# A change to a kernel

A Trainium2 kernel in raw Bass. Each change is traced through the code before it is run; then its result is given, and at the end why.

## The inputs

The reference program's inputs, by name, type and shape:

~~~text
L0_attn_x: float32 [2, 4096, 512]
L0_attn_wq: float32 [512, 512]
L0_attn_wk: float32 [512, 512]
L0_attn_wv: float32 [512, 512]
L0_attn_wo: float32 [512, 512]
L0_attn_wg1: float32 [512, 128]
L0_attn_wg2: float32 [128, 512]
L0_attn_norm_w: float32 [512]
L0_ffn_W_r: float32 [512, 512]
L0_ffn_W_k: float32 [512, 512]
L0_ffn_W_v: float32 [512, 512]
L0_ffn_mu_r: float32 [512]
L0_ffn_mu_k: float32 [512]
L0_c: float32 [2, 512]
L0_wmod: float32 [512, 3072]
~~~

## The kernel

This version passes the check below. Parts that the changes do not touch are left out, as marked.

~~~python
import concourse.bass as bass
from concourse import mybir
from contextlib import ExitStack
F32 = mybir.dt.float32
F32R = mybir.dt.float32r
I32 = mybir.dt.int32
ALU = mybir.AluOpType
ACT = mybir.ActivationFunctionType
P = 128
B, T, E = 2, 4096, 512
H = 4
KT = E // P
TB = 256
NC = TB // P
NB = B * T // TB
# ... lines 16 to 23 stand in the diff
QSCALE = float(2 * P) ** -0.5
XS = 4
def adaln_kernel(nc, x, wq, wk, wv, wo, wg1, wg2, norm_w, W_r, W_k, W_v, mu_r, mu_k, c, wmod, out):
    xf = x.rearrange("b t e -> (b t) e")
    of = out.rearrange("b t e -> (b t) e")
    x2d = nc.dram_tensor("x2_scratch", (B * T, E), F32, kind="Internal").ap()
    def sb(ctx, name, shape, dt=F32):
        return ctx.enter_context(nc.sbuf_tensor(name, shape, dt))
    def sem(ctx, name):
        return ctx.enter_context(nc.semaphore(name))
    def wait(eng, s, value):
        if not isinstance(value, int) or value > 0:
            eng.wait_ge(s, value)
    with ExitStack() as top:
        bank = [top.enter_context(nc.psum_tensor(f"bank{n}", [P, 512], F32)) for n in range(6)]
        lvl2 = top.enter_context(nc.psum_tensor("lvl2", [P, 1024], F32))
        lbank = [lvl2[:, 0:512], lvl2[:, 512:1024]]
        ident = sb(top, "ident", [P, P])
        flags = sb(top, "flags", [P, NB + 1])
        mhalf = sb(top, "mhalf", [P, NC])
        scl = [sb(top, f"scl{n}", [P, NB, KT]) for n in range(2)]
        sft = [sb(top, f"sft{n}", [P, NB, KT]) for n in range(2)]
        gab = sb(top, "gab", [P, 2 * B, E])
        vec = sb(top, "vec", [P, (B + 3) * KT])
        ffn_raw = [sb(top, f"ffn_raw{n}", [P, KT, E]) for n in range(2)]
        w_in = sem(top, "w_in")
        x2_out = [sem(top, f"x2_out{n}") for n in range(2)]
        xs = sb(top, "xs", [P, XS, NC * E])
        xn = sb(top, "xn", [P, NC, E])
        ln1, ln2 = (ln_state(top, sb, sem, f"ln{n}", xs, xn) for n in (1, 2))
        attn = ExitStack()
# ... lines 55 to 61 stand in the diff
        ffn(nc, sb, sem, wait, locals())
def ln_state(ctx, sb, sem, name, xs, xn):
    return {
        "xs": xs, "xn": xn,
        "st": sb(ctx, f"{name}_st", [P, NC, 6]), "mv": sb(ctx, f"{name}_mv", [P, NC, 2]),
        "ve": sb(ctx, f"{name}_ve", [P, NC]), "rs": sb(ctx, f"{name}_rs", [P, NC]),
        "x_in": [sem(ctx, f"{name}_x_in{n}") for n in range(2)],
        "stat": sem(ctx, f"{name}_stat"), "var": sem(ctx, f"{name}_var"), "ve_ready": sem(ctx, f"{name}_ve_ready"),
        "rstd": sem(ctx, f"{name}_rstd"), "xn_ready": sem(ctx, f"{name}_xn_ready"),
# ... lines 71 to 75 left out
def chunk(ln, n, ch):
    return ln["xs"][:, slot(n), ch * E:(ch + 1) * E].rearrange("p a e -> p (a e)")
def ln_load(sp, ln, src, n, par):
    sp.dma_start(ln["xs"][:, slot(n), :].rearrange("p a (c e) -> p (a c) e", c=NC),
                 src[rows(n), :].rearrange("(c p) e -> p c e", p=P)).then_inc(ln["x_in"][par], 16)
def ln_stats(dve, ln, n, half, par):
    dve.wait_ge(ln["x_in"][par], 16 * (half + 1))
    for ch in range(NC):
        last = dve.bn_stats(ln["st"][:, ch, :], chunk(ln, n, ch))
    last.then_inc(ln["stat"], 1)
def ln_var(dve, ln, n):
    for ch in range(NC):
        last = dve.bn_aggr(ln["mv"][:, ch, :], ln["st"][:, ch, :])
# ... lines 89 to 91 left out
def ln_rstd(pool, ln, mhalf, n):
    pool.wait_ge(ln["ve_ready"], n + 1)
    pool.tensor_tensor(out=ln["rs"][:, :], in0=ln["ve"][:, :], in1=mhalf[:, :], op=ALU.pow).then_inc(ln["rstd"], 1)
def ln_apply(dve, ln, n):
    dve.wait_ge(ln["rstd"], n + 1)
    for ch in range(NC):
        last = dve.tensor_scalar(ln["xn"][:, ch, :], chunk(ln, n, ch), ln["mv"][:, ch, 0:1], ln["rs"][:, ch:ch + 1],
# ... lines 99 to 105 stand in the diff
    COLS = (1, 0, 4, 3)
    ORDER = (1, 0, 2, 5, 4, 3)
    with ExitStack() as ctx:
        mod_raw = [sb(ctx, f"mod_raw{n}", [P, KT, E]) for n in range(3)] + env["ffn_raw"]
        mod_raw.append(mod_raw[0])
        raw = {n: sb(ctx, f"raw_{n}", [P, KT, E]) for n in "qkvo"}
        raw["g1"] = sb(ctx, "raw_g1", [P, KT, P])
        raw["g2"] = sb(ctx, "raw_g2", [P, 1, E])
        vrows = sb(ctx, "vrows", [(B + 3) * KT, P])
        cT, nw = env["vec"][:, 0:B * KT], env["vec"][:, B * KT:(B + 1) * KT]
# ... lines 116 to 118 left out
        mean_sb = sb(ctx, "mean_sb", [P, 1, E])
# ... lines 120 to 124 left out
        maskf = sb(ctx, "maskf", [P, 5, 64])
        small_in, vec_turned, vec_sb = (sem(ctx, n) for n in ("small_in", "vec_turned", "vec_sb"))
        mod_in = [sem(ctx, f"mod_in{n}") for n in range(6)]
        raw_in = {n: sem(ctx, f"raw_in_{n}") for n in ("q", "k", "v", "o", "g1", "g2")}
        sig_ready, silu_ready, mod_ready, row_sb, cols_ready, gate_rows, gates_spread = (
            sem(ctx, n) for n in ("sig_ready", "silu_ready", "mod_ready", "row_sb", "cols_ready", "gate_rows", "gates_spread"))
        const_set, step_pool = sem(ctx, "const_set"), sem(ctx, "step_pool")
        mcopy, mag, hi_done, wo_scaled, mean_ready, mean_copied, wo_centred = (
            sem(ctx, n) for n in ("mcopy", "mag", "hi_done", "wo_scaled", "mean_ready", "mean_copied", "wo_centred"))
        order = ["q", "k", "o", "v", "g1", "g2"]
        def vector_load(eng, n, src):
            eng.dma_start(vrows[(B + n) * KT:(B + n + 1) * KT, :], src.rearrange("(k p) -> k p", p=P)).then_inc(small_in, 16)
        with nc.Block() as block:
# ... lines 138 to 188 left out
            def _(pool):
# ... lines 190 to 203 left out
                for n, m in enumerate(LEVELS[:5]):
                    nb = 64 // m
# ... lines 206 to 212 left out
            def _(dve):
# ... lines 214 to 222 left out
                def cols(n):
                    dve.wait_ge(cols_ready, n + 1)
                    half = mcol[:, 2 * n:2 * n + 2, :, :]
                    dve.tensor_copy(half.rearrange("p v k b -> p (v k b)"), lvl2[:, n * 2 * KT * B:(n + 1) * 2 * KT * B]).then_inc(mcopy, 1)
# ... lines 227 to 244 left out
                dve.tensor_tensor(out=raw["o"][:, :, :], in0=raw["o"][:, :, :],
                                  in1=mean_sb[:, :, :].to_broadcast([P, KT, E]), op=ALU.subtract).then_inc(wo_centred, 1)
                dve.wait_ge(row_sb, 4)
                for n, v in enumerate(GATES):
                    dve.scalar_tensor_tensor(out=gmag[:, n, :], in0=mrow[:, v, :], scalar=-1.0, in1=mrow[:, v, :],
                                             op0=ALU.mult, op1=ALU.max)
                    last = dve.tensor_scalar(gsgn[:, n, :], mrow[:, v, :], 0.0, 2.0, ALU.is_ge, ALU.mult)
# ... lines 252 to 254 left out
                dve.wait_ge(mag, 2)
                dve.scalar_tensor_tensor(out=gmag[:, :, :], in0=gsgn[:, :, :], scalar=-1.0, in1=gmag[:, :, :],
                                         op0=ALU.add, op1=ALU.mult).then_inc(gate_rows, 1)
                for n, name in enumerate(("v", "g1", "g2", "o"), 3):
# ... lines 259 to 265 stand in the diff
                pe.wait_ge(small_in, 64)
                n = (B + 3) * KT
                pe.transpose(bank[5][:, 0:n], vrows[:, :], ident[0:n, 0:n]).then_inc(vec_turned, 1)
                pe.wait_ge(silu_ready, 1)
                def mod_rows(n):
                    v = ORDER[n]
                    pe.wait_ge(mod_in[v], 16)
                    for k in range(KT):
                        last = pe.matmul(bank[n][0:B, :], csil[:, :, k], mod_raw[n][:, k, :], start=(k == 0), stop=(k == KT - 1))
                    last.then_inc(mod_ready, 1)
                def mod_cols(n):
                    pe.wait_ge(row_sb, 2 if n == 0 else 6)
                    wait(pe, mcopy, n)
# ... lines 279 to 283 left out
                def spread(n):
                    pe.wait_ge(row_sb, 4)
                    for b in range(B):
                        pe.matmul(bank[n * B + b][:, :], sel[:, b, :], gmag[:, n, :], start=True, stop=True).then_inc(gates_spread, 1)
# ... lines 288 to 291 left out
                for k in range(KT):
                    last = pe.matmul(lvl2[:, 512:1024], mean_m[:, :], raw["o"][:, k, :], start=(k == 0), stop=(k == KT - 1))
                last.then_inc(mean_ready, 1)
                for n in range(2, 5):
                    mod_rows(n)
                pe.wait_ge(gate_rows, 1)
                spread(0)
                mod_rows(5)
# ... lines 300 to 306 stand in the diff
    with ExitStack() as ctx:
        tick = sb(ctx, "tick", [P, 1])
# ... lines 309 to 324 stand in the diff
        y = sb(ctx, "y", [P, NC, E])
        sto = sb(ctx, "sto", [P, NC, 6])
        mvo = sb(ctx, "mvo", [P, NC, 2])
# ... lines 328 to 335 stand in the diff
        rstdo, h_lo, x2_sb = (sem(ctx, n) for n in ("rstdo", "h_lo", "x2_sb"))
        def run(eng, start, body):
            start()
            body(0, 0, True, True, False)
            body(0, 1, True, True, True)
            with eng.Fori(1, NB // 2 - 1) as half:
                body(half, 0, True, True, True)
# ... lines 343 to 353 stand in the diff
                def store(n, par):
                    wait(sp, x2_sb, 2 * (n + 1))
                    sp.dma_start(x2d[rows(n), :].rearrange("(c p) e -> p c e", p=P),
                                 xs[:, slot(n), :].rearrange("p a (c e) -> p (a c) e", c=NC)).then_inc(x_out[par], 16)
                def body(half, par, has_next, has_next2, has_prev):
                    n = 2 * half + par
                    if has_next2:
                        wait(sp, x_out[par], 16 * half)
                        sp.wait_ge(ln["stat"], n + 1)
                        ln_load(sp, ln, xf, n + 2, par)
                    if not has_next:
# ... lines 365 to 372 left out
            def _(pool):
                def carry(ticks):
                    wait(pool, ticked, ticks)
                    pool.tensor_tensor(out=tick[:, :], in0=mhalf[:, 0:1], in1=mhalf[:, 0:1], op=ALU.mult).then_inc(ticked, 1)
                def rstd_o(n):
                    pool.wait_ge(ve_o, n + 1)
                    pool.tensor_tensor(out=rso[:, :], in0=veo[:, :], in1=mhalf[:, :], op=ALU.pow).then_inc(rstdo, 1)
                def h_low(n):
                    wait(pool, h_hi, n + 1)
                    pool.tensor_tensor(out=hT[1][:, :, :], in0=hF[:, :, :], in1=hT[0][:, :, :].bitcast(F32),
                                       op=ALU.subtract).then_inc(h_lo, 1)
                def add(n, ch):
                    wait(pool, y_sb, 2 * n + ch + 1)
                    carry(2 * n + ch)
                    dst = xs[:, slot(n), ch * E:(ch + 1) * E].rearrange("p a e -> p (a e)")
                    pool.tensor_tensor(out=dst, in0=dst, in1=y[:, ch, :], op=ALU.add).then_inc(x2_sb, 1)
# ... lines 389 to 406 left out
                ln_rstd(pool, ln2, mhalf, 0)
# ... lines 408 to 410 left out
            def _(act):
                def h_affine(n):
                    wait(act, h_lo, n)
                    for k in range(KT):
                        if k % 2 == 0:
                            act.wait_ge(mm["t1"], 2 * n + k // 2 + 1)
                        src = bank[5 - 5 * (k // 2)][:, (k % 2) * TB:(k % 2 + 1) * TB]
                        act.activation(hF[:, k, :], src, ACT.Identity, scale=scl[0][:, bass.ds(n, 1), k],
# ... lines 419 to 425 stand in the diff
                    act.activation(K[par][:, 4 * pair:4 * pair + 4, :].rearrange("p g t -> p (g t)"), bank[4 + pair][:, :], ACT.Sigmoid)
                    act.activation(f[:, 4 * pair:4 * pair + 4, :].rearrange("p g t -> p (g t)"), bank[4 + pair][:, :],
                                   ACT.Sigmoid, scale=-1.0).then_inc(k_f, 1)
                def v_copy(n, par, ch):
                    act.wait_ge(mm["v"], 2 * n + ch + 1)
                    act.copy(V[par][:, ch, :], bank[ch][:, :]).then_inc(v_sb, 1)
                def g1_high(n):
                    act.wait_ge(mm["g1"], n + 1)
                    act.copy(g1[0][:, :], bank[2][:, 0:TB]).then_inc(g1_hi, 1)
                def gate(n, par, ch):
                    wait(act, sto_s, 2 * (n - 1))
                    act.wait_ge(mm["gate"], 2 * n + ch + 1)
                    act.activation(og[par][:, ch, :], bank[ch][:, :], ACT.Sigmoid).then_inc(gate_sb, 1)
                def start():
                    for n, src in enumerate((env["W_r"], env["W_k"])):
                        act.dma_start(ffn_raw[n][:, :, :], src.rearrange("(k p) n -> p k n", p=P)).then_inc(w_in, 16)
# ... lines 442 to 446 left out
                    for ch in range(NC):
                        v_copy(0, 0, ch)
# ... lines 449 to 452 left out
                def body(half, par, has_next, has_next2, has_prev):
                    n = 2 * half + par
                    if has_prev:
                        for ch in range(NC):
                            act.wait_ge(mm["t2"], 2 * (n - 1) + ch + 1)
                            act.copy(ogT[0][:, ch, :, :].rearrange("p k t -> p (k t)"), bank[ch][:, :]).then_inc(ogt_hi, 1)
                    if has_next:
                        for pair in range(2):
                            q_gate(n + 1, 1 - par, pair)
# ... lines 462 to 478 stand in the diff
                        act.wait_ge(mm["kt"], 2 * n + ch + 1)
                        act.copy(Kt[:, ch, :, :].rearrange("p h t -> p (h t)"), bank[4 + ch][:, :]).then_inc(kt_sb, 1)
                    if has_next:
# ... lines 482 to 486 left out
                for ch in range(NC):
                    act.wait_ge(mm["t2"], 2 * (NB - 1) + ch + 1)
                    act.copy(ogT[0][:, ch, :, :].rearrange("p k t -> p (k t)"), bank[ch][:, :]).then_inc(ogt_hi, 1)
            @block.vector
            def _(dve):
                def h_high(n):
                    dve.wait_ge(h_full, 4 * (n + 1))
# ... lines 494 to 514 stand in the diff
                                      op=ALU.subtract).then_inc(g1_lo, 1)
                def ogt_low(n, ch):
                    dve.wait_ge(ogt_hi, 2 * n + ch + 1)
                    dve.tensor_tensor(out=ogT[1][:, ch, :, :].rearrange("p k t -> p (k t)"), in0=bank[ch][:, :],
                                      in1=ogT[0][:, ch, :, :].rearrange("p k t -> p (k t)").bitcast(F32),
                                      op=ALU.subtract).then_inc(ogt_lo, 1)
                def wo_scale(n, ch, b):
                    dve.wait_ge(mm["wo"], 2 * n + ch + 1)
                    dve.wait_ge(rstdo, n + 1)
                    wait(dve, x2_sb, 2 * (n - 1) + ch + 1)
                    dve.scalar_tensor_tensor(out=y[:, ch, :], in0=bank[3 - 2 * ch][:, :], scalar=rso[:, ch:ch + 1],
                                             in1=gab[:, bass.ds(b, 1), :].rearrange("p a e -> p (a e)"),
                                             op0=ALU.mult, op1=ALU.mult).then_inc(y_sb, 1)
                def tots(par, m):
                    cnt = G * P // m
                    off = G * P - 2 * cnt
                    t = f[:, :, :].rearrange("p g t -> p (g t)") if m == 1 else Tot[:, off:off + cnt]
                    return t.rearrange("p (n two) -> p n two", two=2)
# ... lines 533 to 588 stand in the diff
                    last.then_inc(varo, 1)
                    dve.wait_ge(varo, n + 1)
# ... lines 591 to 597 stand in the diff
                    h_high(0)
                    dve.wait_ge(mm["t1"], 2)
                    ln_apply(dve, ln, 1)
# ... lines 601 to 618 stand in the diff
                        level_update(n, par, m, idx, has_next2)
                        if m == 1 and has_prev:
# ... lines 621 to 631 stand in the diff
                            ln_stats(dve, ln, n + 2, half + 1, par)
                        if has_next2 and m == 64:
                            ln_var(dve, ln, n + 2)
                    if has_next2:
                        dve.wait_ge(mm["t1"], 2 * (n + 2))
                        ln_apply(dve, ln, n + 2)
                    if has_next:
# ... lines 639 to 641 left out
                    def gated(ch):
                        dve.wait_ge(mm["o"], 2 * n + ch + 1)
                        dve.wait_ge(gate_sb, 2 * n + ch + 1)
                        dve.tensor_tensor(out=og[par][:, ch, :], in0=bank[2][:, :], in1=og[par][:, ch, :], op=ALU.mult).then_inc(og_sb, 1)
# ... lines 646 to 650 left out
                    dve.wait_ge(level, NU * (n + 1))
                    wait(dve, s_flag, n)
# ... lines 653 to 656 left out
                    last.then_inc(s_mid, 1)
                    dve.wait_ge(mm["ds"], 2 * n + 2)
                    dve.wait_ge(s_mid, n + 1)
# ... lines 660 to 662 left out
                    last.then_inc(s_new, 1)
                    dve.wait_ge(s_new, n + 1)
                    dve.tensor_scalar(S[0][:, :, :], S[0][:, :, :], flags[:, bass.ds(n + 1, 1)], None, ALU.mult).then_inc(s_flag, 1)
# ... lines 666 to 685 left out
            def _(pe):
# ... lines 687 to 691 left out
                def t1(n):
# ... lines 693 to 708 left out
                def g1_rows():
                    product(bank[2][:, 0:TB], lambda a, s: W["g1"][a][:, s, :], lambda b, s: hT[b][:, s, :], KT).then_inc(mm["g1"], 1)
# ... lines 711 to 722 left out
                def start():
# ... lines 724 to 727 left out
                    pe.wait_ge(h_full, 4)
# ... lines 729 to 735 left out
                    pe.wait_ge(v_sb, 2)
                    for ch in range(NC):
                        gate_rows(ch)
                    pe.wait_ge(k_f, 2)
                    pe.wait_ge(gate_sb, 1)
                    t1(1)
                def body(half, par, has_next, has_next2, has_prev):
                    n = 2 * half + par
                    q, k = Q[par], K[par]
# ... lines 745 to 779 stand in the diff
                        t2(n - 1, 1 - par, 0)
                        wait(pe, y_sb, 2 * (n - 1))
                        t2(n - 1, 1 - par, 1)
                    if has_next:
                        pe.wait_ge(h_lo, n + 2)
# ... lines 785 to 798 stand in the diff
                    level_product(4)
                    if has_next:
                        pe.wait_ge(h_full, 4 * (n + 2))
                        rows_of("k", 1, 4, "k")
                    level_product(5)
                    if has_next:
                        pe.wait_ge(gate_sb, 2 * (n + 1))
                        wait(pe, ogt_lo, 2 * n)
                        v_rows(0)
                    level_product(6)
                    if has_next:
                        v_rows(1)
                    level_product(7)
                    if has_next:
                        pe.wait_ge(q_sb, 2 * (n + 2))
                        g1_rows()
                    if has_prev and has_next:
                        wait(pe, s_mid, n)
                        wo_rows(n - 1, 0)
                    pe.wait_ge(level, NU * (n + 1))
                    if has_next:
                        pe.wait_ge(k_f, 2 * (n + 2))
                    for ch in range(NC):
                        for h in range(H):
                            last = pe.transpose(bank[4 + ch][:, h * P:(h + 1) * P], k[:, h * NC + ch, :], ident[:, :])
                        last.then_inc(mm["kt"], 1)
                    if has_next:
                        pe.wait_ge(g1_lo, n + 2)
                        for ch in range(NC):
                            pe.wait_ge(v_sb, 2 * (n + 1) + ch + 1)
                            gate_rows(ch)
# ... lines 830 to 840 stand in the diff
                        pe.wait_ge(g1_lo, n + 2)
                    output(0)
                    if has_prev:
                        pe.wait_ge(y_sb, 2 * (n - 1) + 1)
                    elif has_next:
                        pe.wait_ge(q_sb, 2 * (n + 2))
                    for ch in range(NC):
                        pe.wait_ge(kt_sb, 2 * n + ch + 1)
                        if ch == 1:
                            pe.wait_ge(kt_sb, 2 * n + 1)
                        for h in range(H):
                            last = pe.matmul(bank[3 + ch][:, h * P:(h + 1) * P], Kt[:, ch, h, :], V[par][:, ch, h * P:(h + 1) * P],
                                             start=True, stop=True)
                        last.then_inc(mm["ds"], 1)
                    if has_next2:
                        pe.wait_ge(kt_sb, 2 * (n + 1))
                        pe.wait_ge(gate_sb, 2 * (n + 1) + 1)
                        t1(n + 2)
                    if has_prev and has_next:
                        pe.wait_ge(gate_sb, 2 * (n + 2))
                        wo_rows(n - 1, 1)
                    pe.wait_ge(s_mid, n + 1)
# ... lines 863 to 868 left out
                for ch in range(NC):
                    pe.wait_ge(s_mid, NB)
# ... lines 871 to 873 left out
def ffn(nc, sb, sem, wait, env):
    ident, flags, mhalf = (env[n] for n in ("ident", "flags", "mhalf"))
# ... lines 876 to 880 left out
    with ExitStack() as ctx:
# ... lines 882 to 886 left out
        ln, x2_out, xs, xn = (env[n] for n in ("ln2", "x2_out", "xs", "xn"))
# ... lines 888 to 900 left out
        mm = {n: sem(ctx, f"fmm_{n}") for n in ("t", "k", "r", "v")}
# ... lines 902 to 914 left out
        with nc.Block() as block:
# ... lines 916 to 959 left out
            def _(act):
# ... lines 961 to 968 left out
                def high(n, name):
                    ready, used, part, full, done = ((xk_f, "k", xk, xk32, xk_hi) if name == "k" else
# ... lines 971 to 1012 left out
            def _(dve):
                def shift(n, name):
# ... lines 1015 to 1018 left out
                    dst, mu, s = (xk32, muk, xk_f) if name == "k" else (xr32, mur, xr_f)
# ... lines 1020 to 1027 left out
                def low(n, name):
                    part, full, hi_s, lo_s = (xk, xk32, xk_hi, xk_lo) if name == "k" else (xr, xr32, xr_hi, xr_lo)
# ... lines 1030 to 1052 left out
                def body(half, par, has_next, has_next2, has_prev):
                    n = 2 * half + par
                    for pair in range(2):
                        part = rl[:, 2 * pair:2 * pair + 2, :]
# ... lines 1057 to 1060 left out
                    for pair in range(2):
                        part = rl[:, 2 * pair:2 * pair + 2, :]
# ... lines 1063 to 1162 left out
~~~

## The check

Each version is built for the chip and then run in the instruction-level simulator with its race detector on. The run must end, and the outputs must be finite and agree with the reference within bounds. A version can fail by a data race, a semaphore race, a deadlock, NaN or inf, wrong values, a read of memory that it has not written, or a refusal by the build. The simulator fills memory that was never written with NaN and refuses most reads of bytes that still belong to an earlier tile.

## Change 1, to the kernel above

~~~diff
--- before.py
+++ after.py
@@ -16,8 +16,9 @@
 BPB = NB // B
 G = H * NC
 LEVELS = [1, 2, 4, 8, 16, 32, 64]
-NL = len(LEVELS) + 1
-NM = 8
+NL = len(LEVELS)
+NM = 6
+QB = P // 32
 NU = len(LEVELS)
 EPS = 1e-5
 FLOOR = 0.25
@@ -55,7 +56,8 @@
         W = {}
         for name, kt, n in (("q", KT, E), ("k", KT, E), ("v", KT, E), ("o", KT, E), ("g1", KT, P), ("g2", 1, E)):
             W[name] = [sb(attn, f"w{name}_{part}", [P, kt, n], F32R) for part in ("hi", "lo")]
-        masks = sb(attn, "masks", [P, 5, 64], I32)
+        masks = sb(attn, "masks", [P, 5, 16], I32)
+        ident32 = sb(attn, "ident32", [P, 32])
         setup(nc, sb, sem, wait, locals())
         attend(nc, sb, sem, wait, locals())
         attn.close()
@@ -99,7 +101,8 @@
                                  ALU.subtract, ALU.mult)
     last.then_inc(ln["xn_ready"], 1)
 def setup(nc, sb, sem, wait, env):
-    bank, lvl2, ident, flags, mhalf, masks = (env[n] for n in ("bank", "lvl2", "ident", "flags", "mhalf", "masks"))
+    bank, lvl2, ident, flags, mhalf, masks, ident32 = (
+        env[n] for n in ("bank", "lvl2", "ident", "flags", "mhalf", "masks", "ident32"))
     scl, sft, gab, W, ln = (env[n] for n in ("scl", "sft", "gab", "W", "ln1"))
     wmod, c = env["wmod"], env["c"]
     GATES = (2, 5)
@@ -259,7 +262,10 @@
                     low(name, n)
                 cols(1)
                 dve.wait_ge(step_pool, 5 + 2 * 5)
-                dve.tensor_copy(masks[:, :, :], maskf[:, :, :])
+                for b in range(QB):
+                    quad = slice(32 * b, 32 * b + 32)
+                    dve.tensor_copy(masks[quad, :, :], maskf[quad, :, 16 * b:16 * b + 16])
+                    dve.tensor_copy(ident32[quad, :], ident[quad, quad])
             @block.tensor
             def _(pe):
                 pe.wait_ge(const_set, 3)
@@ -300,7 +306,8 @@
                 spread(1)
                 mod_cols(1)
 def attend(nc, sb, sem, wait, env):
-    bank, lvl2, lbank, ident, flags, mhalf, masks = (env[n] for n in ("bank", "lvl2", "lbank", "ident", "flags", "mhalf", "masks"))
+    bank, lbank, ident, flags, mhalf, masks, ident32 = (
+        env[n] for n in ("bank", "lbank", "ident", "flags", "mhalf", "masks", "ident32"))
     W, gab, scl, sft, xf, x2d = (env[n] for n in ("W", "gab", "scl", "sft", "xf", "x2d"))
     ffn_raw, w_in, ln = env["ffn_raw"], env["w_in"], env["ln1"]
     ln2, x_out, xs, xn = (env[n] for n in ("ln2", "x2_out", "xs", "xn"))
@@ -309,16 +316,17 @@
         ticked = sem(ctx, "ticked")
         hF = sb(ctx, "hF", [P, KT, TB])
         hT = [sb(ctx, f"hT_{part}", [P, KT, TB], F32R) for part in ("hi", "lo")]
-        Qx = [sb(ctx, f"Q{n}", [P, G, P + P // 2]) for n in range(2)]
-        Q, Qo = [t[:, :, 0:P] for t in Qx], [t[:, :, P:P + P // 2] for t in Qx]
+        Qx = [sb(ctx, f"Q{n}", [P, G, QB, 48]) for n in range(2)]
+        Q, Qo = [t[:, :, :, 0:32] for t in Qx], [t[:, :, :, 32:48] for t in Qx]
+        Qf = sb(ctx, "Qf", [P, G, P])
         K = [sb(ctx, f"K{n}", [P, G, P]) for n in range(2)]
         f = sb(ctx, "f", [P, G, P])
         V = [sb(ctx, f"V{n}", [P, NC, E]) for n in range(2)]
         og = [sb(ctx, f"og{n}", [P, NC, E]) for n in range(2)]
         g1 = [sb(ctx, f"g1_{part}", [P, TB], F32R) for part in ("hi", "lo")]
-        eq = sb(ctx, "eq", [P, E])
         Tot = sb(ctx, "Tot", [P, G * P])
         A = sb(ctx, "A", [P, G, P])
+        A32 = sb(ctx, "A32", [P, G, 32])
         Kt = sb(ctx, "Kt", [P, NC, H, P])
         S = [sb(ctx, f"S{n}", [P, H, P]) for n in range(NC)]
         ogT = [sb(ctx, f"ogT_{part}", [P, NC, KT, P], F32R) for part in ("hi", "lo")]
@@ -328,8 +336,8 @@
         veo = sb(ctx, "veo", [P, NC])
         rso = sb(ctx, "rso", [P, NC])
         mm = {n: sem(ctx, f"mm_{n}") for n in ("t1", "q", "k", "v", "g1", "gate", "lvl", "kt", "o", "ds", "t2", "wo")}
-        h_full, q_sig, k_f, v_sb, g1_hi, gate_sb, kt_sb, ogt_hi, merged_act = (
-            sem(ctx, n) for n in ("h_full", "q_sig", "k_f", "v_sb", "g1_hi", "gate_sb", "kt_sb", "ogt_hi", "merged_act"))
+        h_full, q_sig, k_f, v_sb, g1_hi, gate_sb, kt_sb, ogt_hi, merged_act, qf_sb = (
+            sem(ctx, n) for n in ("h_full", "q_sig", "k_f", "v_sb", "g1_hi", "gate_sb", "kt_sb", "ogt_hi", "merged_act", "qf_sb"))
         h_hi, q_sb, qodd, f_eq, f_sb, level, merged, g1_lo, ogt_lo, s_mid, s_new, og_sb, sto_s, varo, ve_o, y_sb, s_flag = (
             sem(ctx, n) for n in ("h_hi", "q_sb", "qodd", "f_eq", "f_sb", "level", "merged", "g1_lo", "ogt_lo",
                                   "s_mid", "s_new", "og_sb", "sto_s", "varo", "ve_o", "y_sb", "s_flag"))
@@ -343,11 +351,10 @@
                 body(half, 1, True, True, True)
             body(NB // 2 - 1, 0, True, False, True)
             body(NB // 2 - 1, 1, False, False, True)
-        def level_bank(idx):
-            return lbank[idx % 2]
-        NEAR = [(slice(0, 4), lvl2[:, :].rearrange("p (b c) -> p b c", b=2)[:, :, 0:3 * P]),
-                (slice(4, 6), bank[3][:, :].rearrange("p (b c) -> p b c", b=1)[:, :, 0:3 * P]),
-                (slice(6, 8), bank[4][:, :].rearrange("p (b c) -> p b c", b=1)[:, :, 0:3 * P])]
+        def level_bank(idx, par):
+            return lbank[(idx + par) % 2]
+        def near(par):
+            return level_bank(1, par)[:, 0:G * 48].rearrange("p (g t) -> p g t", g=G)
         with nc.Block() as block:
             @block.sync
             def _(sp):
@@ -419,7 +426,8 @@
                                        bias=sft[0][:, bass.ds(n, 1), k]).then_inc(h_full, 1)
                 def q_gate(n, par, pair):
                     act.wait_ge(mm["q"], 2 * n + pair + 1)
-                    act.activation(Q[par][:, 4 * pair:4 * pair + 4, :], bank[2 + pair][:, :].rearrange("p (g t) -> p g t", t=P),
+                    act.activation(Q[par][:, 4 * pair:4 * pair + 4, :, :],
+                                   bank[2 + pair][:, :].rearrange("p (g b t) -> p g b t", b=QB, t=32),
                                    ACT.Sigmoid).then_inc(q_sig, 1)
                 def k_and_f(n, par, pair):
                     act.wait_ge(mm["k"], 2 * n + pair + 1)
@@ -462,17 +470,23 @@
                         for pair in range(2):
                             k_and_f(n + 1, 1 - par, pair)
                         v_copy(n + 1, 1 - par, 0)
+                    act.wait_ge(merged, NM * (n + 1))
+                    wait(act, mm["o"], 2 * n)
+                    for b in range(QB):
+                        quad = slice(32 * b, 32 * b + 32)
+                        last = act.copy(A[quad, :, quad], A32[quad, :, :])
+                    last.then_inc(merged_act, 1)
+                    act.wait_ge(mm["lvl"], NL * n + 6)
+                    src = level_bank(6, par)[:, 0:G * 32].rearrange("p (g t) -> p g t", g=G)
+                    for q in range(2):
+                        last = act.copy(A[64 * q:64 * q + 32, :, 64 * q + 32:64 * q + 64], src[64 * q:64 * q + 32, :, :])
+                    last.then_inc(merged_act, 1)
+                    if has_next:
+                        v_copy(n + 1, 1 - par, 1)
+                    act.wait_ge(level, NU * n + 6)
+                    act.copy(Qf[:, :, 0:64].rearrange("p g (b t) -> p g b t", b=2), Q[par][:, :, 0:2, :]).then_inc(qf_sb, 1)
                     act.wait_ge(mm["lvl"], NL * n + 7)
-                    act.wait_ge(merged, NM * (n + 1))
-                    src = level_bank(6).rearrange("p (g t) -> p g t", g=G)
-                    for q in range(2):
-                        last = act.copy(A[64 * q:64 * q + 32, :, 64 * q + 32:64 * q + 64],
-                                        src[64 * q:64 * q + 32, :, 32 * q:32 * q + 32])
-                    last.then_inc(merged_act, 1)
-                    if has_next:
-                        v_copy(n + 1, 1 - par, 1)
-                    act.wait_ge(mm["lvl"], NL * n + 8)
-                    act.copy(A[0:64, :, 64:128], level_bank(7).rearrange("p (g t) -> p g t", g=G)[0:64, :, :]).then_inc(merged_act, 1)
+                    act.copy(A[0:64, :, 64:128], level_bank(7, par).rearrange("p (g t) -> p g t", g=G)[0:64, :, :]).then_inc(merged_act, 1)
                     if has_next:
                         g1_high(n + 1)
                     for ch in range(NC):
@@ -494,21 +508,24 @@
                     dve.tensor_copy(hT[0][:, :, :], hF[:, :, :]).then_inc(h_hi, 1)
                 def q_silu(n, par, pair):
                     dve.wait_ge(q_sig, 2 * n + pair + 1)
-                    dst = Q[par][:, 4 * pair:4 * pair + 4, :]
-                    dve.scalar_tensor_tensor(out=dst, in0=bank[2 + pair][:, :].rearrange("p (g t) -> p g t", t=P), scalar=QSCALE, in1=dst,
+                    dst = Q[par][:, 4 * pair:4 * pair + 4, :, :]
+                    dve.scalar_tensor_tensor(out=dst, in0=bank[2 + pair][:, :].rearrange("p (g b t) -> p g b t", b=QB, t=32),
+                                             scalar=QSCALE, in1=dst,
                                              op0=ALU.mult, op1=ALU.mult).then_inc(q_sb, 1)
-                def f_signed(n, par, pair):
+                def f_signed(n, par, pair, eq):
                     dve.wait_ge(k_f, 2 * n + pair + 1)
                     dst = f[:, 4 * pair:4 * pair + 4, :].rearrange("p g t -> p (g t)")
                     wait(dve, f_sb, 2 * n + pair)
-                    dve.tensor_scalar(eq[:, :], dst, 0.5, 2.0, ALU.is_equal, ALU.mult).then_inc(f_eq, 1)
+                    dve.tensor_scalar(eq, dst, 0.5, 2.0, ALU.is_equal, ALU.mult).then_inc(f_eq, 1)
                     dve.wait_ge(f_eq, 2 * n + pair + 1)
-                    dve.scalar_tensor_tensor(out=dst, in0=eq[:, :], scalar=-1.0, in1=dst,
+                    dve.scalar_tensor_tensor(out=dst, in0=eq, scalar=-1.0, in1=dst,
                                              op0=ALU.add, op1=ALU.mult).then_inc(f_sb, 1)
                 def q_odd(n, par):
                     dve.wait_ge(f_sb, 2 * (n + 1))
                     dve.wait_ge(q_sb, 2 * (n + 1))
-                    dve.tensor_tensor(out=Qo[par], in0=Q[par][:, :, 1::2], in1=f[:, :, 1::2], op=ALU.mult).then_inc(qodd, 1)
+                    dve.tensor_tensor(out=Qo[par], in0=Q[par][:, :, :, 1::2],
+                                      in1=f[:, :, :].rearrange("p g (b t) -> p g b t", b=QB)[:, :, :, 1::2],
+                                      op=ALU.mult).then_inc(qodd, 1)
                 def g1_low(n):
                     dve.wait_ge(g1_hi, n + 1)
                     dve.tensor_tensor(out=g1[1][:, :], in0=bank[2][:, 0:TB], in1=g1[0][:, :].bitcast(F32),
@@ -533,56 +550,52 @@
                 def level_update(n, par, m, idx, has_next2):
                     nb = G * P // (2 * m)
                     t = tots(par, m)
+                    dve.wait_ge(mm["lvl"], NL * n + idx)
+                    if idx <= 5:
+                        dve.wait_ge(merged, NM * n + idx)
                     if m == 1:
-                        dve.wait_ge(mm["lvl"], NL * n + 2)
                         dve.wait_ge(qodd, n + 1)
-                        dve.wait_ge(merged, NM * n + 1)
-                        tq, tk = Q[par].rearrange("p g (n two) -> p g n two", two=2), K[par][:, :, 0::2]
+                        tq, tk = Q[par].rearrange("p g b (n two) -> p g b n two", two=2), K[par][:, :, 0::2]
                         fe = f[:, :, 0::2]
-                        dve.tensor_tensor(out=tq[:, :, :, 1], in0=Qo[par], in1=fe, op=ALU.mult)
-                        dve.tensor_tensor(out=tq[:, :, :, 0], in0=tq[:, :, :, 0], in1=fe, op=ALU.mult)
+                        fq = f[:, :, :].rearrange("p g (b t) -> p g b t", b=QB)[:, :, :, 0::2]
+                        dve.tensor_tensor(out=tq[:, :, :, :, 1], in0=Qo[par], in1=fq, op=ALU.mult)
+                        dve.tensor_tensor(out=tq[:, :, :, :, 0], in0=tq[:, :, :, :, 0], in1=fq, op=ALU.mult)
                         dve.tensor_tensor(out=tk, in0=tk, in1=f[:, :, 1::2], op=ALU.mult).then_inc(level, 1)
-                        first_merge(0).then_inc(merged, 1)
-                        diagonal(1)
-                        diagonal(2).then_inc(merged, 1)
-                        dve.wait_ge(merged, NM * n + 3)
+                        level_merge(n, par, 1, 1)
                         dve.tensor_tensor(out=Tot[:, 0:G * P // 2].rearrange("p (g n) -> p g n", g=G), in0=fe,
                                           in1=f[:, :, 1::2], op=ALU.mult)
-                        first_merge(1)
-                        first_merge(2).then_inc(merged, 1)
                         return
                     cnt2 = G * P // (2 * m)
                     off2 = G * P - 2 * cnt2
-                    dve.wait_ge(mm["lvl"], NL * n + idx + 1)
                     dve.wait_ge(level, NU * n + idx - 1)
-                    if idx <= 5:
-                        dve.wait_ge(merged, NM * n + idx + 2)
                     if m == 64 and has_next2:
                         dve.wait_ge(ln["stat"], n + 3)
                     dve.tensor_tensor(out=Tot[:, off2:off2 + cnt2], in0=t[:, :, 0], in1=t[:, :, 1], op=ALU.mult)
-                    q = Q[par].rearrange("p g (n two m) -> p g n two m", two=2, m=m)[:, :, :, 1, :]
-                    tq = t[:, :, 0:1].rearrange("p (g n) one -> p g n one", g=G).to_broadcast([P, G, nb // G, m])
+                    if m <= 16:
+                        q = Q[par].rearrange("p g b (n two m) -> p (g b) n two m", two=2, m=m)[:, :, :, 1, :]
+                        tq = t[:, :, 0:1].rearrange("p (g n) one -> p g n one", g=G * QB).to_broadcast([P, G * QB, 16 // m, m])
+                    else:
+                        c = m // 32
+                        q = Q[par].rearrange("p g (n two c) t -> p (g n) two c t", two=2, c=c)[:, :, 1, :, :]
+                        tq = t[:, :, 0:1].unsqueeze(2).to_broadcast([P, nb, c, 32])
                     k = K[par][:, :, :].rearrange("p g t -> p (g t)").rearrange("p (n two m) -> p n two m", two=2, m=m)[:, :, 0, :]
-                    dve.tensor_tensor(out=q, in0=q, in1=tq, op=ALU.mult)
+                    if m == 64:
+                        wait(dve, mm["o"], 2 * n)
+                        dve.tensor_tensor(out=Qf[:, :, 64:128].rearrange("p g (c t) -> p g c t", c=2), in0=q, in1=tq, op=ALU.mult)
+                    else:
+                        dve.tensor_tensor(out=q, in0=q, in1=tq, op=ALU.mult)
                     dve.tensor_tensor(out=k, in0=k, in1=t[:, :, 1:2].to_broadcast([P, nb, m]), op=ALU.mult).then_inc(level, 1)
-                def level_merge(n, m, idx):
-                    nb = 64 // m
-                    dst = A[:, :, :].rearrange("p g (n two m) -> p g n two m", two=2, m=m)[:, :, :, 1, :]
-                    src = level_bank(idx).rearrange("p (g n m) -> p g n m", g=G, m=m)
+                def level_merge(n, par, m, idx):
+                    nb = 16 // m
+                    dst = A32[:, :, :].rearrange("p g (n two m) -> p g n two m", two=2, m=m)[:, :, :, 1, :]
+                    src = near(par)[:, :, 32:48] if m == 1 else level_bank(idx, par)[:, 0:G * 16].rearrange("p (g t) -> p g t", g=G)
                     msk = masks[:, idx - 1, :].rearrange("p (n m) -> p n m", m=m).unsqueeze(1).to_broadcast([P, G, nb, m])
-                    dve.copy_predicated(dst, msk, src).then_inc(merged, 1)
-                def diagonal(part):
-                    groups, src = NEAR[part]
-                    nb = src.shape[1]
-                    return dve.tensor_tensor(out=A[:, groups, :].rearrange("p (b g) t -> p b g t", b=nb),
-                                             in0=src.rearrange("p b (g t) -> p b g t", g=2)[:, :, :, 0:P],
-                                             in1=ident[:, :].unsqueeze(1).unsqueeze(1).to_broadcast([P, nb, 2, P]), op=ALU.mult)
-                def first_merge(part):
-                    groups, src = NEAR[part]
-                    nb = src.shape[1]
-                    return dve.copy_predicated(A[:, groups, :].rearrange("p (b g) (n two) -> p b g n two", b=nb, two=2)[:, :, :, :, 1],
-                                               masks[:, 0, :].unsqueeze(1).unsqueeze(1).to_broadcast([P, nb, 2, P // 2]),
-                                               src.rearrange("p b (g t) -> p b g t", g=2)[:, :, :, P:P + P // 2])
+                    dve.copy_predicated(dst, msk, src.rearrange("p g (n m) -> p g n m", m=m)).then_inc(merged, 1)
+                def diagonal(n, par):
+                    dve.wait_ge(mm["lvl"], NL * n + 1)
+                    wait(dve, merged_act, 3 * (n - 1) + 1)
+                    dve.tensor_tensor(out=A32[:, :, :], in0=near(par)[:, :, 0:32],
+                                      in1=ident32[:, :].unsqueeze(1).to_broadcast([P, G, 32]), op=ALU.mult).then_inc(merged, 1)
                 def gated_var(n):
                     for ch in range(NC):
                         last = dve.bn_aggr(mvo[:, ch, :], sto[:, ch, :])
@@ -591,7 +604,7 @@
                     dve.tensor_scalar(veo[:, :], mvo[:, :, 1], EPS, None, ALU.add).then_inc(ve_o, 1)
                 def start():
                     dve.memset(S[0][:, :, :], 0.0)
-                    dve.memset(lvl2[:, :], 0.0)
+                    dve.memset(A[:, :, :], 0.0)
                     ln_stats(dve, ln, 1, 0, 1)
                     dve.wait_ge(ln["stat"], 2)
                     ln_var(dve, ln, 1)
@@ -601,18 +614,15 @@
                     for pair in range(2):
                         q_silu(0, 0, pair)
                     for pair in range(2):
-                        f_signed(0, 0, pair)
+                        f_signed(0, 0, pair, y[:, 0, :])
                     q_odd(0, 0)
                     g1_low(0)
                     h_high(1)
                 def body(half, par, has_next, has_next2, has_prev):
                     n = 2 * half + par
                     prev_b = (n - 1) // BPB if has_prev else 0
-                    dve.wait_ge(mm["lvl"], NL * n + 1)
                     wait(dve, sto_s, 2 * n)
-                    wait(dve, mm["o"], 2 * n)
-                    wait(dve, merged_act, 2 * n)
-                    diagonal(0).then_inc(merged, 1)
+                    diagonal(n, par)
                     if has_prev:
                         gated_var(n - 1)
                     for idx, m in enumerate(LEVELS, 1):
@@ -621,11 +631,12 @@
                             ogt_low(n - 1, 0)
                             ogt_low(n - 1, 1)
                         if 1 < m <= 16:
-                            level_merge(n, m, idx)
+                            level_merge(n, par, m, idx)
                         if has_next and m in (2, 4):
                             q_silu(n + 1, 1 - par, m // 4)
                         if has_next and m in (8, 16):
-                            f_signed(n + 1, 1 - par, m // 16)
+                            dve.wait_ge(mm["t1"], 2 * (n + 2))
+                            f_signed(n + 1, 1 - par, m // 16, xn[:, 0, :])
                         if has_next and m == 16:
                             q_odd(n + 1, 1 - par)
                         if has_next2 and m == 32:
@@ -745,35 +756,37 @@
                     def level_product(idx):
                         m = LEVELS[idx - 1]
                         pe.wait_ge(level, NU * n + idx - 1)
-                        pe.wait_ge(merged, NM * n + (2 if idx <= 3 else idx + 1))
-                        dst = level_bank(idx)
+                        if idx == 2:
+                            wait(pe, merged_act, 3 * n)
+                        else:
+                            pe.wait_ge(merged, NM * n + idx - 1)
+                        dst = level_bank(idx, par)
                         for g in range(G):
                             if m <= 16:
-                                for b in range(2):
-                                    part = dst[64 * b:64 * b + 64, g * 64 + 32 * b:g * 64 + 32 * b + 32]
-                                    tokens = slice(64 * b, 64 * b + 64)
-                                    rhs = q[:, g, tokens].rearrange("p (n two m) -> p n two m", two=2, m=m)[:, :, 1, :]
-                                    last = pe.matmul(part.rearrange("p (n m) -> p n m", m=m), k[:, g, tokens], rhs,
+                                for b in range(QB):
+                                    quad = slice(32 * b, 32 * b + 32)
+                                    rhs = q[:, g, b, :].rearrange("p (n two m) -> p n two m", two=2, m=m)[:, :, 1, :]
+                                    last = pe.matmul(dst[quad, g * 16:g * 16 + 16].rearrange("p (n m) -> p n m", m=m), k[:, g, quad], rhs,
                                                      start=True, stop=True)
                             elif m == 32:
-                                for b in range(2):
-                                    last = pe.matmul(dst[64 * b:64 * b + 32, g * 64 + 32 * b:g * 64 + 32 * b + 32],
-                                                     k[:, g, 64 * b:64 * b + 32], q[:, g, 64 * b + 32:64 * b + 64], start=True, stop=True)
+                                for b in (0, 2):
+                                    quad = slice(32 * b, 32 * b + 32)
+                                    last = pe.matmul(dst[quad, g * 32:(g + 1) * 32], k[:, g, quad], q[:, g, b + 1, :], start=True, stop=True)
                             else:
-                                last = pe.matmul(dst[0:64, g * 64:(g + 1) * 64], k[:, g, 0:64], q[:, g, 64:128], start=True, stop=True)
+                                for b in (0, 1):
+                                    quad = slice(32 * b, 32 * b + 32)
+                                    last = pe.matmul(dst[quad, g * 64:(g + 1) * 64].rearrange("p (c t) -> p c t", c=2),
+                                                     k[:, g, quad], q[:, g, 2:4, :], start=True, stop=True)
                         last.then_inc(mm["lvl"], 1)
                     pe.wait_ge(q_sb, 2 * (n + 1))
                     pe.wait_ge(k_f, 2 * (n + 1))
                     pe.wait_ge(qodd, n + 1)
-                    wait(pe, merged_act, 2 * n)
-                    wait(pe, s_new, n)
-                    for part, (groups, dst) in enumerate(NEAR):
-                        for g in range(groups.start, groups.stop):
-                            o = g - groups.start
-                            last = pe.matmul(dst[:, o // 2, 3 * P // 2 * (o % 2):3 * P // 2 * (o % 2 + 1)], k[:, g, :],
-                                             Qx[par][:, g, :], start=True, stop=True)
-                        if part != 1:
-                            last.then_inc(mm["lvl"], 1)
+                    wait(pe, merged_act, 3 * n - 1)
+                    for g in range(G):
+                        for b in range(QB):
+                            quad = slice(32 * b, 32 * b + 32)
+                            last = pe.matmul(near(par)[quad, g, :], k[:, g, quad], Qx[par][:, g, b, :], start=True, stop=True)
+                    last.then_inc(mm["lvl"], 1)
                     if has_prev:
                         if has_next:
                             pe.wait_ge(h_full, 4 * (n + 2))
@@ -785,14 +798,14 @@
                         wait(pe, og_sb, 2 * n)
                         rows_of("q", 0, 2, "q")
                     level_product(2)
-                    if has_next:
-                        pe.wait_ge(merged, NM * n + 4)
+                    wait(pe, s_mid, n)
+                    if has_next:
                         rows_of("q", 1, 2, "q")
                     else:
-                        pe.wait_ge(merged, NM * n + 4)
                         wo_rows(n - 1, 0)
                     level_product(3)
                     if has_next:
+                        wait(pe, s_new, n)
                         rows_of("k", 0, 4, "k")
                     else:
                         wo_rows(n - 1, 1)
@@ -830,11 +843,12 @@
                     def output(ch):
                         for h in range(H):
                             g = h * NC + ch
-                            pe.matmul(bank[2][:, h * P:(h + 1) * P], q[:, g, :], S[ch][:, h, :], start=True, stop=False)
+                            pe.matmul(bank[2][:, h * P:(h + 1) * P], Qf[:, g, :], S[ch][:, h, :], start=True, stop=False)
                             last = pe.matmul(bank[2][:, h * P:(h + 1) * P], A[:, g, :], V[par][:, ch, h * P:(h + 1) * P],
                                              start=False, stop=True)
                         last.then_inc(mm["o"], 1)
-                    pe.wait_ge(merged_act, 2 * (n + 1))
+                    pe.wait_ge(merged_act, 3 * (n + 1))
+                    pe.wait_ge(qf_sb, n + 1)
                     wait(pe, s_flag, n)
                     pe.wait_ge(v_sb, 2 * (n + 1))
                     if has_next:
~~~

### Trace

1. Hunks, in order.
- Constants: NL 8→7, NM 8→6, QB=4.
- `masks` shrinks to [P,5,16]; `ident32` [P,32] is added.
- Setup unpacks `ident32`, then fills both per 32-partition quad.
- Attend stops unpacking `lvl2`. `Qx` becomes [P,8,4,48]; `Qf` and `A32` are added; `eq` goes. Semaphore `qf_sb` is new.
- `level_bank(idx, par)` alternates with block parity; `near(par)` replaces NEAR, which also used banks 3 and 4.
- ACT: 4-D `q_gate`, quad copies A32→A, level 6 and 7 copies, the `Qf` copy; `merged_act` rises by 3 per block.
- DVE: `f_signed` takes scratch (y or xn); `level_update`, `level_merge` and `diagonal` are rewritten; A is memset in place of lvl2.
- PE: quad products, a new `s_mid` wait, the moved `s_new` wait, `output` reads `Qf`.

2. Counts. The near product plus products 2 to 7 give 7 `lvl` increments, so NL=7. `diagonal` plus merges for m=1,2,4,8,16 give 6, so NM=6. `merged_act` gets the quad, level 6 and level 7 copies: 3. For n=0 the thresholds 3n-1 and 3(n-1)+1 are -1 and -2, which `wait` skips. All agree.

3. Are the level banks reused safely? For par=0 the near product and products 3, 5, 7 use lbank[1]; products 2, 4, 6 use lbank[0]. Product 3 waits merged >= 6n+2 (diagonal and merge 1 done); product 4 waits 6n+3 (merge 2); product 7 waits 6n+6 (merge 5). In block 1 the near product uses lbank[0], last held by product 6 of block 0, and `wait(pe, merged_act, 3*n - 1)` = 2 is that copy. Product 2 of block 1 uses lbank[1], last held by product 7, and waits merged_act 3. Different banks also keep DVE and ACT reads off PE writes.

4. The lvl2 memset is gone: is anything unwritten read? For m<=16 all four quads write columns 0:128. The near product writes 8*48=384 columns on all partitions. Level 6 reads partitions 0:32 and 64:96, as b in (0, 2) wrote. Level 7 reads 0:64, as b in (0, 1) wrote. Nothing unwritten is read.

5. A: the memset covers blocks never written. ACT's first write waits merged >= 6, incremented by later DVE work, and also `mm["o"]` >= 2n for PE's last reads. A32 is rewritten only after merged_act 3(n-1)+1, its quad copy. Output waits 3(n+1). The output quads start at 0/32/64/96, the tile positions that the Trainium skill's TensorE page lists; all use one row tile.

6. Qf: level 6 finalises quads 0 and 1; ACT waits level >= 7n+6 and, earlier, `mm["o"]` >= 2n. DVE writes columns 64:128 after its own wait on `mm["o"]`. PE waits `level` NU*(n+1) and `qf_sb`. Shapes: m=32 gives [P,16,1,32], m=64 gives [P,8,2,32], m=4 gives [P,32,4,4]; the broadcasts match. Strides 192 = 4*48 allow the (g b) grouping. Closed.

7. Scratch xn: in block n it holds rows n+1, which t1(n+1) reads. `dve.wait_ge(mm["t1"], 2 * (n + 2))` covers t1(0) to t1(n+1), issued before block n on PE, so it neither races nor blocks. `ln_apply(n + 2)` comes later. Use of y in `start` precedes any `wo_scale`.

8. Moved and new PE waits. `output` uses S[1] after `s_mid`, so bank 3 is presumably released there and bank 4 at `s_new`; the S-update lines are partly left out. Bank 3 is written by `rows_of("q", 1, 2)` after `wait(pe, s_mid, n)`, and bank 4 by `rows_of("k", 0, 4)` after `s_new`. In the last block the transposes into bank 4 wait level >= NU*(n+1), which DVE reaches only after its `s_new` wait of the previous block.

9. Removed waits on DVE's own semaphores. Does Tot still have one between writer and reader? In `level_update` for m=1 the order is: `tk` with `.then_inc(level, 1)`, then `level_merge(n, par, 1, 1)` with merged to 6n+2, then `dve.tensor_tensor(out=Tot[:, 0:G * P // 2]...` with no increment, then `return`. Before the change, `first_merge(2).then_inc(merged, 1)` followed the Tot write, bringing merged to NM*n+4, and level 2 waited `merged >= NM * n + idx + 2` = NM*n+4. That increment covered Tot.

10. Level 2 now, n=0: has_prev is False, so nothing lies between. Its waits are lvl >= 2, merged >= 2, level >= 1. Merged reaches 2 at `level_merge` 1, level reaches 1 at `tk`; both are before the Tot write on the queue. lvl 2 comes from product 2, which itself waits only level 1 (its merged_act wait is skipped), so it does not imply Tot either. Level 2 then reads `tots(par, 2)`: cnt=512, off = 1024-1024 = 0, so Tot[:, 0:512], precisely the bytes just written. No wait covers the write.

11. Does queue order close it? The Trainium skill's VectorE page says that the automatic DRAIN after each op does not make a same-engine read-after-write safe, and that AWS's compiler treats one as needing a semaphore. The code elsewhere obeys that: `dve.wait_ge(f_eq, ...)`, `dve.wait_ge(varo, n + 1)`, `dve.wait_ge(s_new, n + 1)`. For n>=1 two `ogt_low` instructions intervene, but their waits are on `ogt_hi` from ACT, and no wait on a DVE increment after Tot precedes the read. On silicon an intervening op may hide it; the ordering is still missing. Levels 3 and up are covered, because their Tot write precedes the `level` increment that the next level awaits.

12. Remaining: masks take maskf columns 16b:16b+16 for quad b, which are that quad's odd halves for m<=16. SBUF growth is 4096+1024+128-2048-960 = 2240 bytes per partition.

13. Weighing: bank rotation, A, Qf and xn close. The Tot write of level 1 lost the increment behind it, and the first block meets the unordered read at level 2 on every schedule. The forecast is a data race on Tot; the lesser risk is a detector that accepts DVE queue order, in which case the version would pass.

Verdict before the run: it fails with a data race (chance of passing: 14 in 100).

### Result

The version failed with a data race.

~~~text
RaceCondition: Single-core race (core 0)
READ(Tot) without proper synchronization with prior op WRITE(Tot) which is DVE instruction #69, but this READ is only synchronized with DVE instructions through #68.
Prior Instruction I-1014 : DVE TensorTensor out=[dt.float32@Tot_set:[[1024, 128], [1, 512]]] in=[dt.float32@f_set:[[1024, 128], [2, 512]], dt.float32@f_set+1:[[1024, 128], [2, 512]]] op=AluOpType.mult 
Current Instruction I-1018 : DVE TensorTensor wait:S[level]>=1 out=[dt.float32@Tot_set+512:[[1024, 128], [1, 256]]] in=[dt.float32@Tot_set:[[1024, 128], [2, 256]], dt.float32@Tot_set+1:[[1024, 128], [2, 256]]] op=AluOpType.mult 
~~~

## Trying a fix

Steps 9 to 11 found this: WRITE(Tot), DVE #69 (I-1014), follows every level 1 increment. The READ(Tot), I-1018, is synchronized only through #68, the merge. Writing Tot before the level increment lets the existing wait cover it without changing NL, NM or NU.

~~~diff
--- before.py
+++ after.py
@@ -561,8 +561,8 @@
                         dve.tensor_tensor(out=tq[:, :, :, :, 1], in0=Qo[par], in1=fq, op=ALU.mult)
                         dve.tensor_tensor(out=tq[:, :, :, :, 0], in0=tq[:, :, :, :, 0], in1=fq, op=ALU.mult)
+                        dve.tensor_tensor(out=Tot[:, 0:G * P // 2].rearrange("p (g n) -> p g n", g=G), in0=fe,
+                                          in1=f[:, :, 1::2], op=ALU.mult)
                         dve.tensor_tensor(out=tk, in0=tk, in1=f[:, :, 1::2], op=ALU.mult).then_inc(level, 1)
                         level_merge(n, par, 1, 1)
-                        dve.tensor_tensor(out=Tot[:, 0:G * P // 2].rearrange("p (g n) -> p g n", g=G), in0=fe,
-                                          in1=f[:, :, 1::2], op=ALU.mult)
                         return
                     cnt2 = G * P // (2 * m)
~~~

Level 2 waits `level` at NU*n + 1, whose increment now stands after the Tot write, so I-1018's read is covered in every block. No count or space total changes. The earlier f reads are covered by `qodd`, and earlier Tot readers by DVE's own waits on `level` in the previous block. The remaining risk is a second fault that the early stop hid, in bank 3 or 4 reuse around left-out state lines, or in the xn scratch. Chance of passing: 80 in 100.

The patched version passed the check.

The pass confirms the cause and the order chosen: the `level` increment now stands behind the Tot write, and level 2 already waits for it. The patched version was not run on a chip. The patch cures the fault and keeps the whole change. Product 2 on PE, which waits for that `level` count, now also waits for the Tot product, which it does not read. An increment on the Tot write itself, in a semaphore of its own for which level 2 waits, would order the read without holding product 2.

## Why change 1 failed

The deciding rule is in the message and on the VectorE page of the Trainium skill: queue order alone does not make a same-engine read-after-write on DVE safe, and this pair, with no explicit drain between, needs a semaphore. Before the change, `first_merge(2).then_inc(merged, 1)` stood behind the Tot write, and level 2 waited for it. That page measured stale reads with no intervening op, and found that one intervening DVE op removes them. Whether this pair reads stale on a chip was not tested.

The trace in hindsight. The forecast was right, by the right cause: steps 9 and 10 hold, and the failing run confirms them for the first block. Step 2's totals 7, 6 and 3 and step 12's 2240 bytes recount correctly. Step 8 rested partly on left-out S-update lines ("presumably"). The pass of the patched version settles the open doubts of steps 3 to 8 for the simulator, since the patch changes only the place of the Tot write. The failing run also ends step 13's doubt whether the detector accepts DVE queue order alone: it does not.

To carry over. When a rewrite merges, moves or removes steps on one Vector queue, check for each intermediate buffer that an increment its next reader waits for still comes from the writer, from a compute instruction behind it on the queue, or from work that is itself ordered after the write, or that an explicit drain stands between the two.
